# A change to a kernel

A Trainium2 kernel in raw Bass. Each change is traced through the code before it is run; then its result is given, and at the end why.

## The inputs

The reference program's inputs, by name, type and shape:

~~~text
L0_attn_x: float32 [2, 2048, 128]
L0_attn_time_mix_k: float32 [128]
L0_attn_time_mix_v: float32 [128]
L0_attn_time_mix_r: float32 [128]
L0_attn_time_decay: float32 [128]
L0_attn_time_first: float32 [128]
L0_attn_Wk: float32 [128, 128]
L0_attn_Wv: float32 [128, 128]
L0_attn_Wr: float32 [128, 128]
L0_attn_Wo: float32 [128, 128]
L0_attn_ln_w: float32 [128]
L0_attn_ln_b: float32 [128]
L0_ffn_slot_init: float32 [64, 128]
L0_ffn_w1: float32 [256, 64]
L0_ffn_b1: float32 [64]
L0_ffn_w2: float32 [64, 64]
L0_ffn_b2: float32 [64]
L0_ffn_tau: float32 [1]
L0_ffn_Wih: float32 [384, 128]
L0_ffn_Whh: float32 [384, 128]
L0_ffn_bih: float32 [384]
L0_ffn_bhh: float32 [384]
L0_ffn_wq: float32 [128, 32]
L0_ffn_bq: float32 [32]
L0_ffn_wk: float32 [128, 32]
L0_ffn_bk: float32 [32]
L0_ffn_wv: float32 [128, 128]
L0_ffn_bv: float32 [128]
L0_ffn_ln_g: float32 [128]
L0_ffn_ln_b: float32 [128]
L0_ffn_wvp: float32 [128, 128]
L0_ffn_bvp: float32 [128]
L0_ffn_wo: float32 [128, 128]
L0_ffn_bo: float32 [128]
L1_attn_w_rms_mix: float32 [128]
L1_attn_Wg: float32 [128, 128]
L1_attn_bg: float32 [128]
L1_attn_Wv: float32 [128, 128]
L1_attn_bv: float32 [128]
L1_attn_Wd: float32 [128, 128]
L1_attn_bd: float32 [128]
L1_attn_w_rms_attn: float32 [128]
L1_attn_Wqkv: float32 [384, 128]
L1_attn_Wo: float32 [128, 128]
L1_attn_w_rms_ffn: float32 [128]
L1_attn_Wgate: float32 [512, 128]
L1_attn_Wup: float32 [512, 128]
L1_attn_Wout: float32 [128, 512]
L1_ffn_router_ln_scale: float32 [128]
L1_ffn_router_ln_bias: float32 [128]
L1_ffn_router_w: float32 [8, 128]
L1_ffn_router_b: float32 [8]
L1_ffn_expert_ln_scale: float32 [8, 128]
L1_ffn_expert_ln_bias: float32 [8, 128]
L1_ffn_w1: float32 [8, 512, 128]
L1_ffn_b1: float32 [8, 512]
L1_ffn_w2: float32 [8, 128, 512]
L1_ffn_b2: float32 [8, 128]
~~~

## The kernel

This version passes the check below. Parts that the changes do not touch are left out, as marked.

~~~python
from contextlib import ExitStack
import concourse.bass as bass
from concourse import mybir
P = 128
F32 = mybir.dt.float32
BF16 = mybir.dt.bfloat16
U32 = mybir.dt.uint32
I32 = mybir.dt.int32
ALU = mybir.AluOpType
ACT = mybir.ActivationFunctionType
AX_X = mybir.AxisListType.X
B, T, C = 2, 2048, 128
NTOK = B * T
NT = NTOK // P
TG = 4
GW = TG * P
NG = NT // TG
QT = NT // 4
GB = NG // B
SLOTS = 64
NH, DH, DHP = 16, 8, 9
# ... lines 22 to 24 left out
DFF, NF = 512, 4
E = 8
TOP = 2
BT = 2
BW = BT * P
NBLK = TOP * NTOK // BW + E
XTILES = BT * (NBLK + 1)
XW = C + 2
PAD_ID = TOP * NTOK
NEG = -1.0e30
ROOTS = ([("x", 0), ("x", 1), ("xn", 0), ("x", 2), ("xn", 1), ("x", 3), ("xn", 2), ("xn", 3), ("slots", 0)]
         + [("x1", 0), ("x1", 1), ("x1n", 0), ("x1", 2), ("x1n", 1), ("x1", 3), ("x1n", 2), ("x1n", 3)]
         + [("x2", q) for q in range(4)] + [("x3", q) for q in range(4)])
LN_EPS, RMS_EPS, MOE_EPS = 1e-5, 1e-6, 1e-6
HQ = 4
NQ = NH // HQ
R3 = 3
# ... lines 42 to 47 left out
COLS = [("mk", 1), ("mv", 1), ("mr", 1), ("decay", 1), ("first", 1), ("ln_w", 1), ("ln_b", 1), ("bvp", 1),
# ... lines 49 to 52 left out
def root_no(of, q):
    return ROOTS.index((of, q)) + 1
def quarter(q):
    return slice(q * QT, (q + 1) * QT)
# ... lines 57 to 62 left out
def build(nc, x, mat0, mat1, mat2, cols, rows, w2s, bqk, b1s, moe_w1, moe_w2, moe_b2, ids, out):
# ... lines 64 to 70 left out
    q_dram = nc.dram_tensor("q_parts", [3, NH, DH, NTOK], BF16, kind="Internal").ap()
    k_dram = nc.dram_tensor("k_parts", [3, NH, DH, NTOK], BF16, kind="Internal").ap()
    xs_dram = nc.dram_tensor("x_sorted", [XTILES * P, XW], F32, kind="Internal").ap()
    y_dram = nc.dram_tensor("y_by_choice", [PAD_ID + NTOK + XTILES * P, C], F32, kind="Internal").ap()
    with ExitStack() as ctx:
        def sb(name, shape, dt=F32):
            return ctx.enter_context(nc.sbuf_tensor(name, shape, dt))
        def sem(name):
            return ctx.enter_context(nc.semaphore(name))
        M0, M1, M2 = sb("M0", [P, n0]), sb("M1", [P, n1]), sb("M2", [P, n2])
        CO, RO = sb("CO", [P, ncol]), sb("RO", [P, nrow])
        W2S, BQK, B1S = sb("W2S", [64, 64]), sb("BQK", [32, 2]), sb("B1S", [64, 1])
        B2E = sb("B2E", [E, P])
        ACC = sb("ACC", [P, NT, C])
        XN = sb("XN", [P, NT, C + 1])
        BIG = sb("BIG", [P, 4 * NTOK])
        SM = sb("SM", [P, 4096])
        m0 = {k: M0[:, a:b] for k, (a, b) in p0.items()}
        m1 = {k: M1[:, a:b] for k, (a, b) in p1.items()}
        m2 = {k: M2[:, a:b] for k, (a, b) in p2.items()}
        co = {k: CO[:, a:b] for k, (a, b) in pc.items()}
# ... lines 92 to 97 left out
        VE2, RS2 = sb("VE2", [P, NT]), sb("RS2", [P, NT])
# ... lines 99 to 103 left out
        bank = [PS[:, i, :] for i in range(8)]
        bank4 = [b.rearrange("p (t c) -> p t c", t=TG) for b in bank]
# ... lines 106 to 124 left out
        ld_m0, ld_x, ld_m1, ld_m2 = sem("ld_m0"), [sem(f"ld_x{i}") for i in range(4)], sem("ld_m1"), sem("ld_m2")
        ld_small = sem("ld_small")
        ld_w1, ld_w2, x3_added = sem("ld_w1"), sem("ld_w2"), sem("x3_added")
        dve_step, act_step, pool_step = sem("dve_step"), sem("act_step"), sem("pool_step")
        nb_ready, xn_quarter, xn_added, dif_ready = sem("nb_ready"), sem("xn_quarter"), sem("xn_added"), sem("dif_ready")
        alpha_max, alpha_exp, alpha_ready = sem("alpha_max"), sem("alpha_exp"), sem("alpha_ready")
        var_ready, rstd_ready = sem("var_ready"), sem("rstd_ready")
# ... lines 132 to 137 left out
        pre_mm, col_ready = sem("pre_mm"), sem("col_ready")
# ... lines 139 to 169 left out
        XL = BIG[:, 0:NT * XW].rearrange("p (t c) -> p t c", t=NT)
        XLT = BIG[:, NT * XW:NT * XW + NTOK]
        o = NTOK + B * (T + 1) + 2 + NT * SLOTS
        XR = BIG[:, o:o + NT * P].rearrange("p (t c) -> p t c", t=NT)
# ... lines 174 to 181 left out
        alphaT_ready, alphaTs_ready, o_ready, x1_ready = sem("alphaT_ready"), sem("alphaTs_ready"), sem("o_ready"), sem("x1_ready")
        xr2_ready, tr_ready, trs_ready = sem("xr2_ready"), sem("tr_ready"), sem("trs_ready")
# ... lines 184 to 188 left out
        part = [[SM[:, 1024 + 768 * i + 256 * j:1280 + 768 * i + 256 * j].bitcast(BF16) for j in range(3)] for i in range(2)]
        part2 = [[R2[:, 768 * i + 256 * j:768 * i + 256 * j + 256].bitcast(BF16) for j in range(3)] for i in range(2)]
# ... lines 191 to 194 left out
        x3_ready, x3T_ready, x3Ts_ready = sem("x3_ready"), sem("x3T_ready"), sem("x3Ts_ready")
        qkv_ready, q_split, k_split, v_copied = sem("qkv_ready"), sem("q_split"), sem("k_split"), sem("v_copied")
        q_out, k_out = [sem("q_out0"), sem("q_out1")], [sem("k_out0"), sem("k_out1")]
        o = NT * XW
# ... lines 199 to 203 left out
        assert o <= 4 * NTOK
        FN = 11
        SM2 = sb("SM2", [P, (2 + 3 * R3 - 8) * 512])
# ... lines 207 to 213 stand in the diff
        aoT = [R2[:, 1280 + P * i:1280 + P * i + P] for i in range(2)]
        ot_copied, o_turned, zero_bank = sem("ot_copied"), sem("o_turned"), sem("zero_bank")
        NGT_t = sb("NGT", [P, HQ * P])
        NGT = NGT_t[:, :].rearrange("p (h k) -> p h k", h=HQ)
        PSQ = [PS[:, 2 * r:2 * r + 2, :].rearrange("p b (h k) -> p (b h) k", h=2) for r in range(2)]
        zero_col = cst[:, 4:5]
# ... lines 220 to 225 left out
        vd_ready, ao_ready, aoT_ready, aoTs_ready, at_ready, x3_done = sem("vd_ready"), sem("ao_ready"), sem("aoT_ready"), sem("aoTs_ready"), sem("at_ready"), sem("x3_done")
        XF = BIG[:, NTOK:2 * NTOK].rearrange("p (t c) -> p t c", t=NT)
# ... lines 228 to 234 left out
        MW1 = BIG[:, 0:NTOK].rearrange("p (e h) -> p e h", e=E)
        MW2 = BIG[:, 3 * NTOK:4 * NTOK].rearrange("p (e f d) -> p e f d", e=E, f=NF)
        o = 2 * NTOK
        HE = BIG[:, o:o + NF * BW].rearrange("p (f t) -> p f t", f=NF)
        o += NF * BW
        XTS = BIG[:, o:o + BW]
        o += BW
        XI = BIG[:, o:o + BT * XW].rearrange("p (t c) -> p t c", t=BT)
        o += BT * XW
        YB = [BIG[:, o + P * i:o + P * i + P] for i in range(BT)]
# ... lines 245 to 251 stand in the diff
        LE = sb("LE", [P, NT, E])
        OH = [sb("OH0", [P, NT, E]), sb("OH1", [P, NT, E])]
        CUM = sb("CUM", [P, E, NT])
        POS = sb("POS", [P, NT, E])
        ONE = sb("ONE", [P, NT])
        CMP = sb("CMP", [P, E, NTOK // BW])
        NBL, BI, BS = sb("NBL", [P, E]), sb("BI", [P, E]), sb("BS", [P, E])
        BII = sb("BII", [P, E], I32)
        PJ, PJI = sb("PJ", [P, NT, TOP]), sb("PJI", [P, NT, TOP], I32)
        G12 = sb("G12", [P, TOP, NT])
        FT = SM2[:, 0:FN * XW].rearrange("p (t c) -> p t c", t=FN)
# ... lines 263 to 269 stand in the diff
        BLR = sb("BLR", [P, E])
        gTt = [SM[0:E, 512 * i:512 * i + 512] for i in range(2)]
        b1_mm, b1_done, w1_scaled = sem("b1_mm"), sem("b1_done"), sem("w1_scaled")
        gt_ready, gT_ready, gTs_ready, gb_ready, gb_used = sem("gt_ready"), sem("gT_ready"), sem("gTs_ready"), sem("gb_ready"), sem("gb_used")
        up_ready, act_ready, dn_ready, dn_used = sem("up_ready"), sem("act_ready"), sem("dn_ready"), sem("dn_used")
        st_out = sem("st_out")
# ... lines 276 to 281 stand in the diff
        def _(sp):
            def load_x(q):
                sp.dma_start(ACC[:, quarter(q), :], x_v[:, quarter(q), :]).then_inc(ld_x[q], 16)
            load_x(0)
            load_x(1)
            sp.dma_start(M0[:, :], mat0).then_inc(ld_m0, 16)
            for dst, src in ((CO, cols), (W2S, w2s), (BQK, bqk), (B1S, b1s), (B2E, moe_b2)):
                sp.dma_start(dst[:, :], src).then_inc(ld_small, 16)
            sp.dma_start(RO[:, :], rows.partition_broadcast(P)).then_inc(ld_small, 16)
            sp.dma_start(IDS[:, :], ids).then_inc(ld_small, 16)
            load_x(2)
            load_x(3)
            sp.dma_start(M1[:, :], mat1).then_inc(ld_m1, 16)
            sp.dma_start(M2[:, :], mat2).then_inc(ld_m2, 16)
            for n, t in enumerate(range(0, XTILES, FN)):
# ... lines 297 to 313 stand in the diff
                    sp.wait_ge(q_out[i // 2 % 2], 48 * (i // 4 + 1))
                    sp.wait_ge(k_out[i // 2 % 2], 48 * (i // 4 + 1))
                first = i % (NT // 2 // B) == 0
                for p in range(NPART):
                    sp.dma_start(QS[i % 2][8 * p:8 * p + 8, :, :],
                                 q_dram[QP[p]].rearrange("h d t -> d h t")[:, :, i * CW:(i + 1) * CW]).then_inc(q_in[i % 2], 16)
# ... lines 320 to 325 stand in the diff
            sp.wait_ge(ends_ready, 1)
            blocks = sp.value_load(BII[0:1, E - 1:E], min_val=E, max_val=NBLK)
            def block_rows(k):
                return xs_dram[bass.ts(k, BW), :].rearrange("(t p) c -> p t c", p=P)
            sp.dma_start(XI, block_rows(0)).then_inc(xi_ready, 16)
            with sp.Fori(0, blocks) as k:
                sp.wait_ge(xi_used, k + 1)
# ... lines 333 to 339 stand in the diff
                        sp.wait_ge(out_ready, g - 3)
                    for j in range(TOP):
                        src = y_dram[j * NTOK + g * GW:j * NTOK + (g + 1) * GW, :].rearrange("(t p) c -> p t c", p=P)
                        sp.dma_start(YR[g % 4][j], src).then_inc(y_in[g % 4], 16)
                if g >= 1:
                    sp.wait_ge(out_ready, g)
                    sp.dma_start(out_v[:, (g - 1) * TG:g * TG, :], ACC[:, (g - 1) * TG:g * TG, :]).then_inc(st_out, 16)
            sp.wait_ge(st_out, 16 * NG)
        @block.gpsimd
        def _(pool):
            nc.gpsimd.memset(MH[:, :], -0.5).then_inc(pool_step, 1)
            pool.wait_ge(pool_step, 1)
            def root(of, q):
                sl = slice(0, 1) if of == "slots" else quarter(q)
                pool.wait_ge(var_ready, root_no(of, q))
                if of == "x1n":
                    nc.gpsimd.tensor_tensor(RS2[:, sl], VE2[:, sl], MH[:, sl], ALU.pow)
                nc.gpsimd.tensor_tensor(RS[:, sl], VE[:, sl], MH[:, sl], ALU.pow).then_inc(rstd_ready, 1)
            nc.gpsimd.memset(XT[:, :, 0:1], 0.0).then_inc(fills, 1)
            nc.gpsimd.memset(XN[:, :, C:C + 1], 1.0).then_inc(fills, 1)
# ... lines 360 to 369 stand in the diff
            pool.wait_ge(ld_small, 16 * 7)
            pool.wait_ge(pool_step, 3)
            def difference(i):
                b, o = i // GB, (i % GB) * GW
# ... lines 374 to 376 left out
                nc.gpsimd.tensor_tensor(dif[i % 2], XT[:, b, o + 1:o + 1 + GW], XT[:, b, o:o + GW],
                                        ALU.subtract).then_inc(dif_ready, 1)
            def fill(n):
                t = n * FN
                w = min(FN, XTILES - t)
                if n >= 1:
                    pool.wait_ge(ft_out, 16 * n)
                nc.gpsimd.tensor_copy(FT[:, 0:w, C:C + 1], IDS[:, t:t + w].unsqueeze(2)).then_inc(ft_ready, 1)
            NFILL = (XTILES + FN - 1) // FN
# ... lines 386 to 395 stand in the diff
            for t in range(NT):
                for j in range(TOP):
                    pool.indirect_dma_start(xs_dram, bass.IndirectOffsetOnAxis(ap=PJI[:, t, j:j + 1], axis=0),
                                            XL[:, t, :], None).then_inc(xs_ready, 16)
# ... lines 400 to 405 stand in the diff
                    root("x3", q)
                pool.wait_ge(pts_ready, i + 1)
                if i >= R3:
                    pool.wait_ge(pv_ready, i - R3 + 1)
                nc.gpsimd.tensor_tensor(PC4[i % R3], PT4[i % R3], m2["maskcur"].unsqueeze(1).broadcast_to([P, HQ, P]),
                                        ALU.mult).then_inc(pc_ready, 1)
            root("x3", 3)
            for g in range(NG):
                sl = slice(g * TG, (g + 1) * TG)
# ... lines 415 to 427 stand in the diff
            def transposes(dst, src4, n=P):
                for t in range(TG):
                    last = tr(dst[0:n, t * P:(t + 1) * P], src4[:, t, 0:n], ident)
                return last
            pe.wait_ge(ld_m0, 16)
            pe.wait_ge(col_ready, 2)
            mm(bank[2][0:64, 0:1], m0["w1b"], col_t[:, 3:4], start=True, stop=True).then_inc(pre_mm, 1)
            for g in range(NG + 2):
                if g < NG:
# ... lines 437 to 442 left out
                    transposes(bank[1], XN[:, g * TG:(g + 1) * TG, :]).then_inc(xnT_ready, 1)
                if 1 <= g <= NG:
# ... lines 445 to 450 left out
                    mm(bank[2][0:64, :], m0["w1a"], xnT[i % 2], start=True, stop=True).then_inc(h1_ready, 1)
                if g >= 2:
                    i = g - 2
                    pe.wait_ge(h_ready, i + 1)
                    if i == 0:
                        pe.wait_ge(col_ready, 3)
# ... lines 457 to 533 left out
            for g in range(NG):
                if g >= 2:
                    pe.wait_ge(x1_ready, g - 1)
# ... lines 537 to 539 left out
                last.then_inc(o_ready, 1)
            pe.wait_ge(ld_m2, 16)
            pe.wait_ge(x1_ready, NG)
            mm(bank[1][:, 0:E], co["rln_b"].broadcast_to([P, P]), m2["router"], start=True, stop=True)
            pe.wait_ge(col_ready, 4)
            for g in range(NG + 1):
                if g < NG:
# ... lines 547 to 549 left out
                    transposes(bank[7], XL[:, g * TG:(g + 1) * TG, :]).then_inc(xlT_ready, 1)
# ... lines 551 to 555 left out
            def row_counts():
# ... lines 557 to 559 left out
                mm(bank[0][:, 0:NT * E], m2["ones"], M2d, start=True, stop=True).then_inc(count_mm, 1)
# ... lines 561 to 566 left out
            def gates_bias(i):
# ... lines 568 to 570 left out
                if i >= 2:
                    pe.wait_ge(gb_used, i - 1)
                for t in range(TG):
                    last = mm(bank4[i % 2][:, t, :], gTt[i % 2][:, t * P:(t + 1) * P], B2E[:, :], start=True, stop=True)
# ... lines 575 to 581 stand in the diff
                if 1 <= g <= NG:
                    i = g - 1
                    pe.wait_ge(trs_ready, i + 1)
                    if i >= 1:
                        pe.wait_ge(gate_ready, i)
                    for j, w in enumerate(("Wg", "Wv", "Wd")):
                        last = mm(bank[3 + j], m2[w], xrT[i % 2], start=True, stop=True)
# ... lines 589 to 604 left out
            for g in range(NG + 1):
                if g < NG:
# ... lines 607 to 609 left out
                    transposes(bank[0], XR[:, g * TG:(g + 1) * TG, :]).then_inc(x3T_ready, 1)
                if g >= 1:
                    i = g - 1
                    pe.wait_ge(x3Ts_ready, i + 1)
                    if i >= 2:
                        pe.wait_ge(q_split, i - 1)
                        pe.wait_ge(k_split, i - 1)
# ... lines 617 to 625 left out
            def scores(i):
# ... lines 627 to 634 left out
                first = c % (NT // B) == 0
# ... lines 636 to 649 left out
            def weighted(i):
                c, hq = i // NQ, i % NQ
                first = c % (NT // B) == 0
# ... lines 653 to 657 left out
                for h in range(HQ):
# ... lines 659 to 662 left out
                    else:
                        mm(dst, VN[:, c - 1, hh, :], PT4[i % R3][:, h, :], start=True, stop=False)
                        last = mm(dst, VD[:, c % 2, hh, :], PC4[i % R3][:, h, :], start=False, stop=True)
# ... lines 666 to 672 left out
                last.then_inc(o_turned, 1)
            def heads_turn(c):
                pe.wait_ge(ao_ready, c + 1)
# ... lines 676 to 687 stand in the diff
                    scores(i)
                if 2 <= i <= N + 1:
                    weights_turn(i - 2)
# ... lines 691 to 707 left out
            for g in range(NG + 2):
# ... lines 709 to 716 left out
                if g >= 2:
                    i = g - 2
                    pe.wait_ge(gu_used, NF * (i + 1))
# ... lines 720 to 753 left out
        def _(act):
            A = nc.scalar.activation
# ... lines 756 to 766 left out
            for g in range(NG + 1):
# ... lines 768 to 775 left out
                if g >= 1:
# ... lines 777 to 782 left out
                    A(hT[i % 2], bank[2][0:64, :], ACT.Gelu, bias=B1S[:, :]).then_inc(h_ready, 1)
                if g + 2 < NG:
                    second_norm(g + 2)
                if g >= 1:
# ... lines 787 to 790 left out
                    A(rT[i % 2], bank[6], ACT.Tanh, scale=0.5).then_inc(r_ready, 1)
            for b in range(B):
                act.wait_ge(alpha_max, b + 1)
                A(LG[:, batch(b), :], LG[:, batch(b), :], ACT.Exp).then_inc(alpha_exp, 1)
            def alpha_copy(g):
                act.wait_ge(alphaT_ready, g + 1)
                nc.scalar.copy(AT[:, g * GW:(g + 1) * GW], bank[1][0:64, :]).then_inc(alphaTs_ready, 1)
# ... lines 798 to 801 left out
            A(rz_t, rz_t, ACT.Tanh, scale=0.5).then_inc(slot_act, 1)
            alpha_copy(1)
            act.wait_ge(slot_dve, 4)
            A(n_t, n_t, ACT.Tanh).then_inc(slot_act, 1)
# ... lines 806 to 811 left out
            A(pe_t, sc_t, ACT.Exp, bias=cst[:, 2:3], accum_out=cst[:, 3:4]).then_inc(slot_act, 1)
# ... lines 813 to 815 left out
            alpha_copy(6)
            act.wait_ge(slot_pe, 9)
            nc.scalar.copy(yT_t, bank[4][:, 0:P]).then_inc(slot_act, 1)
# ... lines 819 to 833 stand in the diff
                    nc.scalar.copy(XLT[:, i * GW:(i + 1) * GW], bank[7]).then_inc(xlTs_ready, 1)
            act.wait_ge(gates_ready, 1)
            A(LE[:, :, :], LE[:, :, :], ACT.Exp).then_inc(gates_ready, 1)
            for g in range(NG + 1):
                if g < NG:
# ... lines 839 to 841 left out
                    A(xrT[g % 2], bank[2], ACT.Identity, bias=zero_col, scale=co["w_mix"]).then_inc(trs_ready, 1)
                if g >= 1:
# ... lines 844 to 849 left out
                    A(ta_t[i % 2], bank[5], ACT.Tanh, scale=0.5, bias=cst[:, 1:2]).then_inc(gate_ready, 1)
# ... lines 851 to 854 left out
            def scale_x2(g):
                if g * TG % QT == 0:
                    act.wait_ge(rstd_ready, root_no("x2", g * TG // QT))
# ... lines 858 to 861 left out
            for g in range(NG + 1):
                if g + 1 < NG:
                    scale_x2(g + 1)
                if g < NG:
                    act.wait_ge(x3T_ready, g + 1)
                    if g >= 2:
                        act.wait_ge(qkv_ready, g - 1)
                    A(x3T[g % 2], bank[0], ACT.Identity, bias=zero_col, scale=co["w_attn"]).then_inc(x3Ts_ready, 1)
                if g >= 1:
# ... lines 871 to 873 left out
                    if i >= 2:
                        act.wait_ge(q_out[i % 2], 48 * (i // 2))
                        act.wait_ge(k_out[i % 2], 48 * (i // 2))
                    A(part[i % 2][0], bank[o], ACT.Copy, scale=DH ** -0.5).then_inc(q_hi, 1)
                    nc.scalar.copy(part2[i % 2][0], bank[o + 1]).then_inc(k_hi, 1)
                    nc.scalar.copy(VN[:, i * TG:(i + 1) * TG, :, 0:DH],
                                   bank[o + 2].rearrange("p (t h d) -> p t h d", t=TG, h=NH)).then_inc(v_copied, 1)
            def exps(i):
                act.wait_ge(d_ready, i + 1)
                if i >= R3:
                    act.wait_ge(pt_ready, i - R3 + 1)
                for h in range(HQ):
                    last = A(P4[i % R3][:, h, :], PSQ[i % 2][:, h, P:2 * P], ACT.Exp, bias=NM[:, i % 2, h:h + 1])
                last.then_inc(p_ready, 1)
            def turned(i):
                act.wait_ge(pt_ready, i + 1)
                if i >= R3:
# ... lines 891 to 903 stand in the diff
                if ends_chunk(i - LAG_HEADS - 1):
                    c = (i - LAG_HEADS - 1) // NQ
                    act.wait_ge(aoT_ready, c + 1)
                    if c >= 2:
                        act.wait_ge(at_ready, c - 1)
                    nc.scalar.copy(aoT[c % 2], bank[7][:, 0:P]).then_inc(aoTs_ready, 1)
# ... lines 910 to 914 left out
            act.wait_ge(xs_ready, 16 * NT * TOP)
            def scale_x3(g):
                if g * TG % QT == 0:
                    act.wait_ge(rstd_ready, root_no("x3", g * TG // QT))
# ... lines 919 to 922 left out
            for g in range(NG + 1):
                if g + 1 < NG:
                    scale_x3(g + 1)
                if g < NG:
                    act.wait_ge(xfT_ready, g + 1)
                    if g >= 2:
                        act.wait_ge(gu_ready, NF * (g - 1))
                    A(xfT[g % 2], bank[0], ACT.Identity, bias=zero_col, scale=co["w_ffn"]).then_inc(xfTs_ready, 1)
                if g >= 1:
                    for f in range(NF):
# ... lines 933 to 936 left out
                        A(th_t[n % 2], bank[1 + 2 * (n % 2)], ACT.Tanh, scale=0.5).then_inc(th_ready, 1)
            act.wait_ge(ff_ready, NG)
            act.sem_inc(act_ready, 1)
            ends = [0] + [act.value_load(BII[0:1, e:e + 1], min_val=e + 1, max_val=NBLK) for e in range(E)]
            for e in range(E):
                with act.Fori(ends[e], ends[e + 1]) as k:
                    act.wait_ge(dn_ready, k * BT + 1)
                    for f in range(NF):
                        act.wait_ge(up_ready, k * NF + (f + 1))
                        A(HE[:, f, :], bank[f][:, 0:BW], ACT.Gelu, bias=B1C[:, e * NF + f:e * NF + f + 1]).then_inc(act_ready, 1)
        @block.vector
        def _(dve):
            V = nc.vector
            st = Steps(dve, dve_step)
            def statistics(of, q, src, eps, eps2=None):
                sl = slice(0, 1) if of == "slots" else quarter(q)
                if of == "x":
                    dve.wait_ge(ld_x[q], 16)
                for t in range(sl.start, sl.stop):
                    st(V.bn_stats(ST[:, t, :], src[:, t, 0:C]))
                st.wait()
                for t in range(sl.start, sl.stop):
                    st(V.bn_aggr(MV[:, t, :], ST[:, t, :]))
                st.wait()
                root_input(of, q, sl, eps, eps2)
            def root_input(of, q, sl, eps, eps2=None):
                n = root_no(of, q)
                before = [i + 1 for i, (_, p) in enumerate(ROOTS[:n - 1]) if p == q]
                if before:
                    dve.wait_ge(rstd_ready, before[-1])
# ... lines 967 to 977 left out
                if eps is not None:
                    last = V.tensor_scalar(VE[:, sl], v, eps, None, ALU.add)
                last.then_inc(var_ready, 1)
            def first_norm(of, q, src):
                dve.wait_ge(rstd_ready, root_no(of, q))
                for t in range(q * QT, (q + 1) * QT):
                    last = normalise(XN, src, t)
                    if t < (q + 1) * QT - 1:
                        st(last)
                last.then_inc(xn_quarter, 1)
                dve.wait_ge(xn_quarter, q + 1 + (4 if of == "x1" else 0))
            def minus_mean(of, q):
                dve.wait_ge(rstd_ready, root_no(of, q))
# ... lines 991 to 999 stand in the diff
                    first_norm(first, q, src)
                    statistics(second, q, XN, LN_EPS if eps2 is None else MOE_EPS, eps2)
# ... lines 1002 to 1007 stand in the diff
                return V.tensor_scalar(dst[:, t, 0:C], src[:, t, 0:C], MV[:, t, 0:1], RS[:, t:t + 1], ALU.subtract, ALU.mult)
            def constants():
                dve.wait_ge(ld_small, 16 * 7)
                dve.wait_ge(act_pre, 3)
                st(V.tensor_scalar(col_t[:, 0:1], col_t[:, 4:5], 0.5, 0.5, ALU.mult, ALU.add))
                st(V.tensor_scalar(cst[:, 0:1], co["bg"], 0.5, None, ALU.mult))
                st(V.tensor_scalar(cst[:, 1:2], co["bd"], 0.5, None, ALU.mult))
# ... lines 1015 to 1021 left out
                V.tensor_scalar(col_t[:, 3:4], col_t[:, 5:6], 1.0 / SLOTS, None, ALU.mult).then_inc(col_ready, 2)
# ... lines 1023 to 1026 left out
                V.tensor_scalar(W2S[:, :], W2S[:, :], col_t[0:64, 7:8], None, ALU.mult).then_inc(col_ready, 1)
# ... lines 1028 to 1031 left out
            def alpha_start(b):
                st.wait()
                sl = batch(b)
# ... lines 1035 to 1038 left out
            for g in range(NG + 3):
# ... lines 1040 to 1052 left out
                if 2 <= g <= NG + 1:
# ... lines 1054 to 1071 left out
                    sl = slice(i * TG, (i + 1) * TG)
# ... lines 1073 to 1080 left out
                if g >= 3:
# ... lines 1082 to 1084 left out
                    sl = slice(i * TG, (i + 1) * TG)
# ... lines 1086 to 1091 left out
            for b in range(B):
                sl = batch(b)
# ... lines 1094 to 1153 left out
            yy3 = yy_t.unsqueeze(1)
            statistics("slots", 0, yy3, LN_EPS)
            dve.wait_ge(rstd_ready, root_no("slots", 0))
            st(V.tensor_scalar(yy_t, yy_t, MV[:, 0, 0:1], RS[:, 0:1], ALU.subtract, ALU.mult))
            st.wait()
            st(V.tensor_tensor(yy_t, yy_t, ro["ln_g"], ALU.mult))
            st.wait()
            V.tensor_tensor(yy_t, yy_t, ro["ln_b"], ALU.add).then_inc(slot_dve, 1)
# ... lines 1162 to 1176 stand in the diff
            st(V.tensor_tensor(LE[:, :, :], bank[0][:, 0:NT * E].rearrange("p (t e) -> p t e", t=NT),
                               BLT[:, :].unsqueeze(1).broadcast_to([P, NT, E]), ALU.add))
            st.wait()
            for t in range(NT):
# ... lines 1181 to 1185 left out
            V.tensor_tensor(LE[:, :, :], LE[:, :, :], V8[:, :, 0:1].broadcast_to([P, NT, E]),
# ... lines 1187 to 1215 left out
            before = bank[1][:, 0:NT * E].rearrange("p (t e) -> p t e", t=NT)
# ... lines 1217 to 1244 left out
            for g in range(NG + 2):
# ... lines 1246 to 1257 left out
                if 1 <= g <= NG:
                    i = g - 1
                    sl = slice(i * TG, (i + 1) * TG)
# ... lines 1261 to 1266 left out
                if g >= 2:
                    i = g - 2
                    sl = slice(i * TG, (i + 1) * TG)
# ... lines 1270 to 1273 left out
            for g in range(NG):
                o = 1 + 3 * (g % 2)
                for (hi, src, scale, parts, r, split) in ((q_hi, bank[o], DH ** -0.5, part[g % 2], rest[0], q_split),
                                                          (k_hi, bank[o + 1], 1.0, part2[g % 2], rest[1], k_split)):
                    dve.wait_ge(hi, g + 1)
                    if g >= 1:
                        dve.wait_ge(split, g)
# ... lines 1281 to 1284 left out
                    V.tensor_tensor(parts[2], r, parts[1], ALU.subtract).then_inc(split, 1)
            dve.wait_ge(v_copied, NG)
            dve.wait_ge(q_split, NG)
            dve.wait_ge(k_split, NG)
            V.memset(cst[:, 9:10], 0.0).then_inc(phase_done, 1)
            maskp = m2["maskprev"].bitcast(U32).unsqueeze(1).broadcast_to([P, HQ, P])
            def softmax_input(i):
                c, r = i // NQ, i % 2
                first = c % (NT // B) == 0
# ... lines 1294 to 1305 left out
            def heads_out(c):
# ... lines 1307 to 1312 left out
                st(V.reciprocal(RC[:, :], o3[:, :, DH]))
                st.wait()
                V.tensor_tensor(AO[c % 2].rearrange("p (h d) -> p h d", h=NH), o3[:, :, 0:DH],
# ... lines 1316 to 1322 stand in the diff
                st(V.bn_stats(ST[:, c, :], XN[:, c, 0:C]))
                st.wait()
                st(V.bn_aggr(MV[:, c, :], ST[:, c, :]))
                if c % QT == QT - 1:
                    st.wait()
                    q = c // QT
                    root_input("x3", q, quarter(q), None, RMS_EPS)
# ... lines 1330 to 1343 left out
            def ff_add(i):
                sl = slice(i * TG, (i + 1) * TG)
# ... lines 1346 to 1349 left out
            for g in range(NG + 1):
                if g < NG:
                    for f in range(NF):
# ... lines 1353 to 1361 left out
                        V.tensor_tensor(hf_t[g % 2][:, f * GW:(f + 1) * GW], t1_t[n % 2], bank[2 + 2 * (n % 2)],
                                        ALU.mult).then_inc(gu_used, 1)
                if g >= 1:
                    ff_add(g - 1)
                if g < E:
                    V.tensor_scalar(MW1[:, g, :], MW1[:, g, :], co["els"][:, g:g + 1], None, ALU.mult).then_inc(w1_scaled, 1)
# ... lines 1368 to 1389 stand in the diff
                dve.wait_ge(y_in[g % 4], 16 * TOP * (g // 4 + 1))
                for j in range(TOP):
                    for t in range(TG):
                        n = g * TG + t
                        last = V.scalar_tensor_tensor(out=ACC[:, n, :], in0=YR[g % 4][j][:, t, :], scalar=G12[:, j, n:n + 1],
                                                      in1=ACC[:, n, :], op0=ALU.mult, op1=ALU.add)
# ... lines 1396 to 1400 left out
def kernel(**inp):
# ... lines 1402 to 1414 left out
    mat0 = pack(MAT0, {"Wk": arr(a + "Wk").T, "Wv": arr(a + "Wv").T, "Wr": arr(a + "Wr").T, "Wo": arr(a + "Wo").T,
                       "w1a": w1[:C], "w1b": w1[C:], "slotT": slot.T, "slotT2": np.tile(slot.T, (1, B)),
# ... lines 1417 to 1425 left out
    cols = pack(COLS, {"mk": arr(a + "time_mix_k")[:, None], "mv": arr(a + "time_mix_v")[:, None],
# ... lines 1427 to 1455 left out
~~~

## The check

Each version is built for the chip and then run in the instruction-level simulator with its race detector on. The run must end, and the outputs must be finite and agree with the reference within bounds. A version can fail by a data race, a semaphore race, a deadlock, NaN or inf, wrong values, a read of memory that it has not written, or a refusal by the build. The simulator fills memory that was never written with NaN and refuses most reads of bytes that still belong to an earlier tile.

## Change 1, to the kernel above

~~~diff
--- before.py
+++ after.py
@@ -207,7 +207,7 @@
         assert FN * XW <= (2 + 3 * R3 - 8) * 512
         tiles4 = [a[:, 512 * i:512 * i + 512].rearrange("p (h k) -> p h k", h=HQ)
                   for a, n in ((SM, 8), (SM2, 3 * R3 - 6)) for i in range(n)]
-        D4, P4, PT4, PC4 = tiles4[0:2], tiles4[2:2 + R3], tiles4[2 + R3:2 + 2 * R3], tiles4[2 + 2 * R3:2 + 3 * R3]
+        P4, PT4, PC4 = [tiles4[0], tiles4[1], tiles4[7]], [tiles4[5], tiles4[6], tiles4[8]], tiles4[2:5]
         ROT = 2 * NQ
         OT = [R2[:, P * i:P * i + P] for i in range(ROT)]
         AO = [R2[:, 1024 + P * i:1024 + P * i + P] for i in range(2)]
@@ -245,7 +245,8 @@
         YR = [[BIG[:, NTOK + 1024 * i + 512 * j:NTOK + 1024 * i + 512 * j + 512].rearrange("p (t c) -> p t c", t=TG)
                for j in range(TOP)] for i in range(4)]
         IDT = sb("IDT", [P, BT, 2])
-        DST = sb("DST", [P, BT])
+        IDN = sb("IDN", [P, BT, 2])
+        DST = sb("DST", [P, BT, 2])
         DSTI = sb("DSTI", [P, BT], I32)
         IDS = sb("IDS", [P, XTILES])
         GT = sb("GT", [P, NT, E])
@@ -263,7 +264,7 @@
         ft_ready, ft_out, count_mm, pos_ready, xs_ready = sem("ft_ready"), sem("ft_out"), sem("count_mm"), sem("pos_ready"), sem("xs_ready")
         m_ready, ends_ready = sem("m_ready"), sem("ends_ready")
         xi_ready, xi_used, x_turned, xT_ready = sem("xi_ready"), sem("xi_used"), sem("x_turned"), sem("xT_ready")
-        idx_ready, y_copied, y_sent, y_in = sem("idx_ready"), sem("y_copied"), sem("y_sent"), [sem(f"y_in{i}") for i in range(4)]
+        idx_ready, y_copied, y_sent, y_in = sem("idx_ready"), sem("y_copied"), [sem(f"y_sent{t}") for t in range(BT)], [sem(f"y_in{i}") for i in range(4)]
         out_ready = sem("out_ready")
         y_seen, loads_seen = sem("y_seen"), sem("loads_seen")
         B1C = sb("B1C", [P, E * NF])
@@ -276,6 +277,8 @@
         N = NT * NQ
         LAG_SUMS, LAG_HEADS, LAG_PROJ, LAG = 6, 7, 8, 11
         assert E * NF == NT
+        def bias_columns(c):
+            return range(2 * c - NT, 2 * c - NT + 2) if c >= NT // 2 else ()
         def ends_chunk(i):
             return 0 <= i < N and i % NQ == NQ - 1
         @block.sync
@@ -297,17 +300,7 @@
                 w = min(FN, XTILES - t)
                 sp.wait_ge(ft_ready, n + 1)
                 sp.dma_start(xs_dram[t * P:(t + w) * P, :].rearrange("(t p) c -> p t c", p=P), FT[:, 0:w, :]).then_inc(ft_out, 16)
-            for g in range(NG):
-                for (split, parts, dram, went) in ((q_split, part, q_dram, q_out), (k_split, part2, k_dram, k_out)):
-                    sp.wait_ge(split, g + 1)
-                    for j in range(3):
-                        sp.dma_start(dram[j].rearrange("h d t -> (h d) t")[:, g * GW:(g + 1) * GW],
-                                     parts[g % 2][j]).then_inc(went[g % 2], 16)
-            sp.wait_ge(x3T_ready, NG)
-            for i in range(NT // 2):
-                if i == 1:
-                    sp.wait_ge(xs_ready, 16 * NT * TOP)
-                    sp.dma_start(MW1, moe_w1).then_inc(ld_w1, 16)
+            def load_pair(i):
                 if i >= 2:
                     sp.wait_ge(s_ready, 2 * NQ * (i - 1))
                 if i % 2 == 0:
@@ -320,6 +313,23 @@
                     lo = P if first else 0
                     sp.dma_start(KS[i % 2][8 * p:8 * p + 8, :, lo:3 * P],
                                  k_dram[KP[p]].rearrange("h d t -> d h t")[:, :, i * CW - P + lo:(i + 1) * CW]).then_inc(k_in[i % 2], 16)
+            for g in range(NG):
+                if g == NG - 2:
+                    sp.wait_ge(x3T_ready, NG // 2)
+                    load_pair(0)
+                if g == NG - 1:
+                    sp.wait_ge(x3T_ready, NG)
+                    load_pair(1)
+                for (split, parts, dram, went) in ((q_split, part, q_dram, q_out), (k_split, part2, k_dram, k_out)):
+                    sp.wait_ge(split, g + 1)
+                    for j in range(3):
+                        sp.dma_start(dram[j].rearrange("h d t -> (h d) t")[:, g * GW:(g + 1) * GW],
+                                     parts[g % 2][j]).then_inc(went[g % 2], 16)
+            for i in range(2, NT // 2):
+                if i == 4:
+                    sp.wait_ge(xs_ready, 16 * NT * TOP)
+                    sp.dma_start(MW1, moe_w1).then_inc(ld_w1, 16)
+                load_pair(i)
             meet(sp, 5)
             sp.dma_start(MW2, moe_w2).then_inc(ld_w2, 16)
             sp.wait_ge(ff_ready, NG - 1)
@@ -333,7 +343,9 @@
                 sp.dma_start(XI, block_rows(k + 1)).then_inc(xi_ready, 16)
             sp.wait_ge(xi_ready, blocks * 16 + 16)
             sp.sem_inc(loads_seen, 1)
-            sp.wait_ge(y_sent, blocks * (16 * BT) + 16)
+            for t in range(BT):
+                sp.wait_ge(y_sent[t], blocks * 16 + 16)
+                sp.sem_inc(loads_seen, 1)
             for g in range(NG + 1):
                 if g < NG:
                     if g >= 4:
@@ -360,10 +372,6 @@
             nc.gpsimd.memset(VN[:, :, :, DH:DHP], 1.0).then_inc(fills, 1)
             for of, q in ROOTS[:8]:
                 root(of, q)
-            for q in range(4):
-                pool.wait_ge(xn_quarter, q + 1)
-                nc.gpsimd.tensor_tensor(ACC[:, quarter(q), :], ACC[:, quarter(q), :], XN[:, quarter(q), 0:C],
-                                        ALU.add).then_inc(xn_added, 1)
             nc.gpsimd.memset(FT[:, :, :], 0.0).then_inc(pool_step, 1)
             pool.wait_ge(pool_step, 2)
             nc.gpsimd.memset(FT[:, :, C + 1:C + 2], -1.0).then_inc(pool_step, 1)
@@ -386,10 +394,18 @@
             for n in range(max(NFILL, NG)):
                 if n < NG:
                     difference(n)
+                if 1 <= n <= 4:
+                    q = n - 1
+                    pool.wait_ge(xn_quarter, n)
+                    nc.gpsimd.tensor_tensor(ACC[:, quarter(q), :], ACC[:, quarter(q), :], XN[:, quarter(q), 0:C],
+                                            ALU.add).then_inc(xn_added, 1)
                 if n < NFILL:
                     fill(n)
             for of, q in ROOTS[8:17]:
                 root(of, q)
+            for q in range(4):
+                nc.gpsimd.tensor_tensor(XR[:, quarter(q), :], XN[:, quarter(q), 0:C],
+                                        RS2[:, quarter(q)].unsqueeze(2).broadcast_to([P, QT, C]), ALU.mult).then_inc(xr2_ready, 1)
             pool.wait_ge(ft_out, 16 * NFILL)
             pool.wait_ge(pos_ready, 1)
             X2_ROOTS = (6, 11, 17, 23)
@@ -400,6 +416,8 @@
                 if t in X2_ROOTS:
                     root("x2", X2_ROOTS.index(t))
             meet(pool, 4)
+            for r in range(2):
+                pool.wait_ge(q_out[r], 48 * NG // 2)
             for i in range(NT * NQ):
                 if i >= QT * NQ + LAG and (i - LAG) % (QT * NQ) == 0:
                     q = (i - LAG) // (QT * NQ) - 1
@@ -415,13 +433,14 @@
                 nc.gpsimd.tensor_tensor(ACC[:, sl, :], ACC[:, sl, :], XN[:, sl, 0:C], ALU.add).then_inc(x3_added, 1)
             pool.wait_ge(ends_ready, 1)
             blocks = pool.value_load(BII[0:1, E - 1:E], min_val=E, max_val=NBLK)
-            pool.dma_start(y_dram[PAD_ID + NTOK + XTILES * P - 1:, 0:NT], ONE[0:1, :]).then_inc(y_sent, 16)
+            for t in range(BT):
+                pool.dma_start(y_dram[PAD_ID + NTOK + XTILES * P - 1 - t, 0:NT].unsqueeze(0), ONE[0:1, :]).then_inc(y_sent[t], 16)
             with pool.Fori(0, blocks) as k:
                 for t in range(BT):
                     pool.wait_ge(y_copied, k * BT + (t + 2))
                     pool.sem_inc(y_seen, 1)
                     pool.indirect_dma_start(y_dram, bass.IndirectOffsetOnAxis(ap=DSTI[:, t:t + 1], axis=0),
-                                            YB[t], None).then_inc(y_sent, 16)
+                                            YB[t], None).then_inc(y_sent[t], 16)
         @block.tensor
         def _(pe):
             mm, tr = nc.tensor.matmul, nc.tensor.transpose
@@ -575,7 +594,7 @@
                 last.then_inc(gb_ready, 1)
             for g in range(NG + 2):
                 if g < NG:
-                    pe.wait_ge(xr2_ready, g + 1)
+                    pe.wait_ge(xr2_ready, g * TG // QT + 1)
                     if g >= 1:
                         pe.wait_ge(trs_ready, g)
                     transposes(bank[2], XR[:, g * TG:(g + 1) * TG, :]).then_inc(tr_ready, 1)
@@ -676,12 +695,14 @@
                 tr(bank[7][:, 0:P], AO[c % 2], ident).then_inc(aoT_ready, 1)
             def out_proj(c):
                 pe.wait_ge(aoTs_ready, c + 1)
-                mm(bank[7][:, 0:P], aoT[c % 2], m2["Wo"], start=True, stop=True)
-                if c == 0:
+                last = mm(bank[7][:, 0:P], aoT[c % 2], m2["Wo"], start=True, stop=True)
+                if c == NT // 2:
                     pe.wait_ge(ld_w1, 16)
-                e, f = c // NF, c % NF
-                mm(bank[7][:, P:P + 1], MW1[:, e, f * P:(f + 1) * P], co["elb"][:, e:e + 1],
-                   start=True, stop=True).then_inc(at_ready, 1)
+                for j, n in enumerate(bias_columns(c)):
+                    e, f = n // NF, n % NF
+                    last = mm(bank[7][:, P + j:P + j + 1], MW1[:, e, f * P:(f + 1) * P], co["elb"][:, e:e + 1],
+                              start=True, stop=True)
+                last.then_inc(at_ready, 1)
             pe.wait_ge(zero_bank, 1)
             for i in range(N + LAG):
                 if i < N:
@@ -819,15 +840,13 @@
             alpha_copy(7)
             act.wait_ge(slot_pe, 10)
             A(svT_t, bank[5][:, 0:P], ACT.Identity, bias=co["bvp"]).then_inc(slot_act, 1)
+            act.wait_ge(o_ready, NG)
             for g in range(NG + 1):
                 if g < NG:
                     act.wait_ge(nb_ready, 4 + g * TG // QT + 1)
                     for t in range(g * TG, (g + 1) * TG):
                         last = A(XL[:, t, 0:C], XN[:, t, 0:C], ACT.Identity, bias=NB[:, t:t + 1], scale=RS[:, t:t + 1])
                     last.then_inc(xl_ready, 1)
-                    for t in range(g * TG, (g + 1) * TG):
-                        last = A(XR[:, t, :], XN[:, t, 0:C], ACT.Identity, bias=zero_col, scale=RS2[:, t:t + 1])
-                    last.then_inc(xr2_ready, 1)
                 if g >= 1:
                     i = g - 1
                     act.wait_ge(xlT_ready, i + 1)
@@ -891,13 +910,13 @@
                     act.wait_ge(pv_ready, i - R3 + 1)
                     act.wait_ge(pc_ready, i - R3 + 1)
                 nc.scalar.copy(PT4[i % R3], bank4[4 + i % 2]).then_inc(pts_ready, 1)
-            for r in range(2):
-                act.wait_ge(q_out[r], 48 * NG // 2)
-                act.wait_ge(k_out[r], 48 * NG // 2)
             for i in range(N + LAG):
                 if 5 <= i <= N + 4:
                     j = i - 5
                     act.wait_ge(pv_ready, j + 1)
+                    if j == 0:
+                        for r in range(2):
+                            act.wait_ge(k_out[r], 48 * NG // 2)
                     if j >= ROT:
                         act.wait_ge(o_turned, (j - ROT) // NQ + 1)
                     nc.scalar.copy(OT[j % ROT], bank[6][:, 0:P]).then_inc(ot_copied, 1)
@@ -991,9 +1010,10 @@
                 sl = quarter(q)
                 V.scalar_tensor_tensor(out=NB[:, sl], in0=MV[:, sl, 0], scalar=-1.0, in1=RS[:, sl],
                                        op0=ALU.mult, op1=ALU.mult).then_inc(nb_ready, 1)
-            def two_norms(first, second, src, eps2, between=None):
-                statistics(first, 0, src, LN_EPS)
-                statistics(first, 1, src, LN_EPS)
+            def two_norms(first, second, src, eps2, between=None, before=lambda q: None):
+                for q in range(2):
+                    before(q)
+                    statistics(first, q, src, LN_EPS)
                 if between:
                     between()
                 for q in range(4):
@@ -1002,6 +1022,7 @@
                     if q >= 1:
                         minus_mean(second, q - 1)
                     if q + 2 < 4:
+                        before(q + 2)
                         statistics(first, q + 2, src, LN_EPS)
                 minus_mean(second, 3)
             def normalise(dst, src, t):
@@ -1162,15 +1183,17 @@
             dve.wait_ge(slot_pe, 11)
             V.tensor_tensor(SVO[:, :, :], bank[0][0:64, 0:B * P].rearrange("p (b c) -> p b c", b=B),
                             ro["bo"][0:64, :].unsqueeze(1).broadcast_to([64, B, P]), ALU.add).then_inc(phase_done, 1)
-            for g in range(NG):
-                sl = slice(g * TG, (g + 1) * TG)
-                dve.wait_ge(o_ready, g + 1)
-                V.tensor_tensor(ACC[:, sl, :], ACC[:, sl, :], bank4[1 + g % 2], ALU.add).then_inc(x1_ready, 1)
-            dve.wait_ge(ld_m2, 16)
-            V.tensor_scalar(BLR[:, :], m2["router"], co["rln_s"], None, ALU.mult).then_inc(col_ready, 1)
-            dve.wait_ge(x1_ready, NG)
-            st(V.tensor_scalar(XL[:, :, C:C + 1], IDS[:, 0:NT].unsqueeze(2), float(-PAD_ID), None, ALU.add))
-            two_norms("x1", "x1n", ACC, RMS_EPS)
+            def x1_quarter(q):
+                for g in range(q * QT // TG, (q + 1) * QT // TG):
+                    sl = slice(g * TG, (g + 1) * TG)
+                    dve.wait_ge(o_ready, g + 1)
+                    V.tensor_tensor(ACC[:, sl, :], ACC[:, sl, :], bank4[1 + g % 2], ALU.add).then_inc(x1_ready, 1)
+                dve.wait_ge(x1_ready, (q + 1) * QT // TG)
+                if q == 3:
+                    dve.wait_ge(ld_m2, 16)
+                    V.tensor_scalar(BLR[:, :], m2["router"], co["rln_s"], None, ALU.mult).then_inc(col_ready, 1)
+                    st(V.tensor_scalar(XL[:, :, C:C + 1], IDS[:, 0:NT].unsqueeze(2), float(-PAD_ID), None, ALU.add))
+            two_norms("x1", "x1n", ACC, RMS_EPS, before=x1_quarter)
             dve.wait_ge(rl_ready, 1)
             st(V.tensor_tensor(BLT[:, :], bank[1][:, 0:E], ro["router_b"], ALU.add))
             st.wait()
@@ -1316,7 +1339,10 @@
                                 RC[:, :].unsqueeze(2).broadcast_to([P, NH, DH]), ALU.mult).then_inc(ao_ready, 1)
             def residual(c):
                 dve.wait_ge(at_ready, c + 1)
-                st(V.tensor_tensor(B1C[:, c:c + 1], bank[7][:, P:P + 1], co["b1"][:, c:c + 1], ALU.add))
+                cols = bias_columns(c)
+                if cols:
+                    a, b = cols[0], cols[-1] + 1
+                    st(V.tensor_tensor(B1C[:, a:b], bank[7][:, P:P + b - a], co["b1"][:, a:b], ALU.add))
                 V.tensor_tensor(XN[:, c, 0:C], XN[:, c, 0:C], bank[7][:, 0:P], ALU.add).then_inc(x3_done, 1)
             def x3_statistics(c):
                 dve.wait_ge(x3_done, c + 1)
@@ -1368,22 +1394,26 @@
             dve.wait_ge(ff_used, NG)
             ends = [0] + [dve.value_load(BII[0:1, e:e + 1], min_val=e + 1, max_val=NBLK) for e in range(E)]
             dve.sem_inc(y_copied, 1)
+            dve.sem_inc(idx_ready, 1)
             dve.wait_ge(x_turned, 1)
             V.tensor_copy(XTS, bank[4][:, 0:BW]).then_inc(xT_ready, 1)
             V.tensor_copy(IDT[:, :, :], XI[:, :, C:XW]).then_inc(xi_used, 1)
             for e in range(E):
                 with dve.Fori(ends[e], ends[e + 1]) as k:
                     dve.wait_ge(x_turned, k + 2)
+                    dve.wait_ge(idx_ready, k * (3 + BT) + 1)
+                    V.tensor_copy(IDN[:, :, :], XI[:, :, C:XW]).then_inc(xi_used, 1)
+                    dve.wait_ge(xi_used, k + 2)
                     dve.wait_ge(up_ready, k * NF + NF)
                     V.tensor_copy(XTS, bank[4][:, 0:BW]).then_inc(xT_ready, 1)
-                    dve.wait_ge(y_sent, k * (16 * BT) + 16)
-                    dve.wait_ge(xi_used, k + 1)
-                    V.tensor_scalar(DST[:, :], IDT[:, :, 1], float(e), float(NTOK), ALU.not_equal, ALU.mult).then_inc(idx_ready, 1)
-                    dve.wait_ge(idx_ready, k * 2 + 1)
-                    V.tensor_tensor(DSTI[:, :], DST[:, :], IDT[:, :, 0], ALU.add).then_inc(idx_ready, 1)
-                    dve.wait_ge(idx_ready, k * 2 + 2)
-                    V.tensor_copy(IDT[:, :, :], XI[:, :, C:XW]).then_inc(xi_used, 1)
+                    V.tensor_scalar(DST[:, :, 0], IDT[:, :, 1], float(e), float(NTOK), ALU.not_equal, ALU.mult).then_inc(idx_ready, 1)
+                    dve.wait_ge(idx_ready, k * (3 + BT) + 2)
+                    V.tensor_tensor(DST[:, :, 1], DST[:, :, 0], IDT[:, :, 0], ALU.add).then_inc(idx_ready, 1)
+                    dve.wait_ge(idx_ready, k * (3 + BT) + 3)
+                    V.tensor_copy(IDT[:, :, :], IDN[:, :, :]).then_inc(idx_ready, 1)
                     for t in range(BT):
+                        dve.wait_ge(y_sent[t], k * 16 + 16)
+                        V.tensor_copy(DSTI[:, t:t + 1], DST[:, t:t + 1, 1]).then_inc(idx_ready, 1)
                         dve.wait_ge(dn_ready, k * BT + (t + 2))
                         V.tensor_copy(YB[t], bank[5 + t][:, 0:P]).then_inc(y_copied, 1)
             for g in range(NG):
~~~

### Trace

1. The diff, in order.
 - Tiles: D4 dropped; P4 = tiles 0,1,7; PT4 = 5,6,8; PC4 = 2,3,4 (SM, SM2).
 - IDN added; DST becomes [P,BT,2].
 - y_sent becomes two semaphores.
 - bias_columns added.
 - SP: load_pair, with pairs 0 and 1 moved among the q/k stores; MW1 load at i == 4; final waits on y_sent[t].
 - Pool: xn_added adds moved into the fill loop; XR product moved from ACT to Pool; q_out waits added; two dummy stores; per-t y_sent.
 - PE: xr2_ready counted per quarter; bias matmuls two at a time for c >= 16.
 - ACT: o_ready wait added, XR writes removed, k_out wait moved.
 - DVE: x1 add folded into two_norms; residual's B1C pairs; expert loop reordered.

2. Tiles. tiles4 has 8 + 3 = 11 entries, so index 8 exists. `part` fills SM 1024..2559, which is tiles 2, 3, 4, now PC4, written by Pool. Is the q store still reading them? Pool waits `q_out[r], 48 * NG // 2` = 192; each r gets 4 groups x 3 x 16 = 192. Closed. PT4[2] is SM2[0:512], under FT, and its writer is now ACT. Pool waits `ft_out, 16 * NFILL` before the x2 roots, and ACT's scale_x2 waits rstd_ready for those roots, so FT's stores have landed. P4[0] and P4[1] cover SM 0..1023; exps(0) waits d_ready, which follows DVE's q/k splitting and PE's scores. exps reads PSQ, and no printed line reads D4.

3. k_out. `part2` fills R2 0..1535, with OT, AO and aoT over it. ACT's first OT write is j == 0, immediately after both k_out waits of 192. AO follows o_turned, which follows ot_copied, and aoT comes later. Each write is behind the wait.

4. SP order. Can `x3T_ready, NG` at g == 7 hang? Transposes of group 7 need scale_x2(7), x3Ts_ready 7 and, from PE's i = 5, q_split 4. Splits of groups 0..5 need only stores already issued at g <= 5. No cycle. load_pair(0) waits q_out[0], k_out[0] >= 48; ACT refilled part[0] for group 2 only after that same 48, so other increments cannot meet it. Pair 14 waits 48 x 4 on index 1, which is group 7.
 Does an early pair 0 overwrite XR? XR starts at 4096 + 4098 + 2 + 2048 = 10244. The layout of QS and KS starts from o = 4160 in left-out lines. With bf16 widths 2048 and 3072 and QS first, KS[0] would end at 11328, inside tile 8, group 2; x3T_ready >= 4 covers tiles 0..15. The exact layout is unseen.
 MW1 at i == 4 still waits all xs_ready, and PE first uses it at c == 16 after ld_w1. The scatter does not depend on attention, so this cannot lock.

5. Bias columns. c = 16 gives 0,1; c = 31 gives 30,31; all 32 columns of B1C are written. The three matmuls in bank 7 are each start and stop; the Trainium skill's PSUM page says the first-matmul flag clears bits and leaves data, so earlier columns survive. at_ready sits on the last matmul.

6. x1. before(0), before(1) handle groups 0..3; before(2) comes after first_norm(0); before(3) handles 6,7 with waits 2,4,6,8 on x1_ready. PE needs x1_ready g - 1, which DVE reaches because Pool's x1 roots need only quarter statistics. ACT's XL write now has `o_ready, NG`, covering PE reads in BIG. col_ready reaches 4 in before(3), which does not wait on PE's router matmul. XL's column C is written after o_ready 8.

7. xn_added. Pool adds quarters at n = 1..4, waiting xn_quarter n. NFILL = ceil(82/11) = 8 and NG = 8, so all four trips occur. A DVE wait on xn_added lies in left-out lines; printed lines show no cycle.

8. XR on Pool. `nc.gpsimd.tensor_tensor(XR[...], XN[...], RS2[...]...)` has SBUF fp32 operands only. Pool has waited var_ready for x1n quarter 3, which follows all XN writes and DVE's o_ready 8, so XN and BIG are safe. PE's counts run 1,1,2,2,3,3,4,4.
 Who wrote RS2? Pool's own root, with no wait between `RS2[:, sl] ... ALU.pow` of quarters 2, 3 and the product. Is this unordered? The passing code does put pool_step waits between overlapping Pool memsets, which is a warning. The Trainium skill's GPSIMD page states that core k serves the same 16 partitions of each instruction and begins the next only after its own share of the last; the stale read concerns partitions of a different core. RS2 is read on the partitions that wrote it, with no shift. On silicon this closes. For quarter 3, the RS pow and three large products also lie between. How strictly the race detector treats such a pair is unsettled.

9. Expert loop. idx_ready starts at 1 and gains 5 per trip: DST0, DST1, IDT, DSTI0, DSTI1. k = 0 waits 1, 2, 3 and ends at 6 = 5 x 1 + 1. k = 5 waits 26, 27, 28 and ends at 31. IDN is overwritten only after all of the previous trip; the IDT copy follows IDN through `xi_used, k + 2` and follows both readers through 5k + 3. xi_used is 1 initially and k + 2 after trip k; SP waits k + 1, and IDN was read after x_turned k + 2, so XI is free.
 DSTI[t] and YB[t] are rewritten after y_sent[t] >= 16k + 16: one dummy plus k scatters, exact. Pool's y_copied wait k*2 + t + 2 falls on the YB copy, which is behind DSTI on DVE; first_norm relies on the same completion order through its last increment. Last trip: SP waits blocks x 16 + 16 on each.

10. DRAM rows. Scatter 1 of trip k-1 may now overlap scatter 0 of trip k. Token rows are unique per choice. Pads use the row's own id plus NTOK. Dummies hit the last two rows, ids of tile 81, while at most 40 blocks (tiles 0..79) are scattered. Disjoint. `[row, 0:NT].unsqueeze(0)` is [1,32], matching ONE[0:1,:]. loads_seen now reaches 3.

11. Space grows by 24 bytes a partition: negligible.

12. Weighing: no certain fault emerged. The riskiest new access is Pool's read of RS2 just after its own write, closed by the per-core order of step 8; if the detector demands a wait there, the failure would be a data race. Second is pair 0's early load, held by x3T_ready 4. The forecast is a narrow pass.

Verdict before the run: it passes the check (chance of passing: 57 in 100).

### Result

The version failed with a data race.

~~~text
RaceCondition: Single-core race (core 0)
READ(RS2) without proper synchronization with prior op WRITE(RS2) which is Pool instruction #49, but this READ is only synchronized with Pool instructions through #48.
Prior Instruction I-540 :  PL TensorTensor wait:S[var_ready]>=16 out=[dt.float32@RS2_set+16:[[32, 128], [1, 8]]] in=[dt.float32@VE2_set+16:[[32, 128], [1, 8]], dt.float32@MH_set+16:[[32, 128], [1, 8]]] op=AluOpType.pow 
Current Instruction I-547 :  PL TensorTensor out=[dt.float32@BIG_set+12292:[[16384, 128], [1, 1024]]] in=[dt.float32@XN_set+2064:[[4128, 128], [129, 8], [1, 128]], dt.float32@RS2_set+16:[[32, 128], [1, 8], [0, 128]]] op=AluOpType.mult  update:S[xr2_ready]++1
~~~

## Trying a fix

Step 8 names this pair. Write #49 is root("x1n", 2)'s RS2 pow, at `var_ready` 16; read I-547 is quarter 2's XR product, ordered only through #48. The product moved to Pool without a wait; it needs one on Pool's completed x1n roots.

~~~diff
--- before.py
+++ after.py
@@ -404,4 +404,5 @@
             for of, q in ROOTS[8:17]:
                 root(of, q)
+            pool.wait_ge(rstd_ready, root_no("x1n", 3))
             for q in range(4):
                 nc.gpsimd.tensor_tensor(XR[:, quarter(q), :], XN[:, quarter(q), 0:C],
~~~

`rstd_ready` reaches 17 with the x1n root of quarter 3, after both quarter 2 and quarter 3 wrote RS2, so the wait covers every RS2 write. Seventeen roots precede it on Pool, so the count is exact and cannot lock. No space or count changes. The remaining risk is a hidden fault later on: the early load of pair 0 over BIG, or the rearranged score tiles. A pass is somewhat more likely than not. Chance of passing: 70 in 100.

The patched version passed the check.

The run confirms that the added wait clears the reported race and that no second fault follows in the check; the patched version was not run on a chip. The patch cures the fault, and the product stays on Pool. The wait stands before quarter 0's product, so it also holds the products of quarters 0 and 1, whose RS2 writes (roots 12 and 14) were already covered through root 15. Quarter 3, unnamed by the message, had the same open read and is covered too; the printed lines show no further place to mend.

## Why change 1 failed

The message gives the check's rule: Pool program order alone does not order a read after a Pool write. Before the change ACT read RS2 behind `nb_ready`, which `minus_mean` raised after that root's `rstd_ready`. Chip harm is unsettled (not run): RS2 starts at partition 0 on both sides, so each core reads what it wrote, and the Trainium skill's GPSIMD page describes stale reads only of a different core's partitions.

The trace in hindsight. Step 8 found the exact pair and asked "Is this unordered?", then closed it with "On silicon this closes" and left the detector's treatment "unsettled". It did not let the check's own rule decide a forecast about the check.

Printed code argued for a wait: Pool waits on its own increment after the MH memset (`pool.wait_ge(pool_step, 1)`) and between the FT memsets, and DVE waits on its own `xn_quarter`, `xi_used` and `idx_ready`.

Step 8's "no wait" was also wrong for quarter 2: `var_ready` >= 17 stands between its write and its read. DVE raises that count in `root_input("x1n", 3)` after waiting through `before[-1]` for root 15, one short of the 16 needed. The instructions lying between, which step 8 offered as comfort, order nothing for the detector.

Step 12 named this as the riskiest access and the right failure class, but ranked it below a pass.

To carry over. When work moves onto the engine that produces its input, find an explicit drain between the two, or a wait, direct or through another engine, that comes after that engine's completion increment for the last write. Trace any indirect wait to the exact count it implies: here `var_ready` 17 guaranteed only root 15.
